# A change to a kernel

A Trainium2 kernel in raw Bass. Each change is traced through the code before it is run; then its result is given, and at the end why.

## The inputs

From the reference program:

~~~python
kernel_name = 'mk_flamingo_gated_d4_seqx_r4_c39a11'
~~~

The reference program's inputs, by name, type and shape:

~~~text
x: float32 [2, 1024, 256]
ctx_1024: float32 [2, 77, 256]
g_xattn: float32 [4]
g_ffn: float32 [4]
L0_ffn_w_gate: float32 [704, 256]
L0_ffn_w_up: float32 [704, 256]
L0_ffn_w_down: float32 [256, 704]
L1_xattn_Wq: float32 [256, 256]
L1_xattn_bq: float32 [256]
L1_xattn_Wk: float32 [256, 256]
L1_xattn_bk: float32 [256]
L1_xattn_Wv: float32 [256, 256]
L1_xattn_bv: float32 [256]
L1_xattn_We: float32 [256, 256]
L1_xattn_be: float32 [256]
L1_ffn_W1: float32 [256, 1024]
L1_ffn_b1: float32 [1024]
L1_ffn_W2: float32 [1024, 256]
L1_ffn_b2: float32 [256]
L2_xattn_ln_gamma: float32 [256]
L2_xattn_ln_beta: float32 [256]
L2_xattn_w_q: float32 [256, 1024]
L2_xattn_w_kv: float32 [256, 2048]
L2_xattn_w_out: float32 [1024, 256]
L2_xattn_b_out: float32 [256]
L2_xattn_gate: float32 [1]
L2_ffn_kernel: float32 [256, 256]
L2_ffn_bias: float32 [256]
L2_ffn_a: float32 [256, 16]
L2_ffn_b: float32 [16, 256]
L3_xattn_Wq: float32 [256, 256]
L3_xattn_bq: float32 [256]
L3_xattn_Wk: float32 [256, 256]
L3_xattn_bk: float32 [256]
L3_xattn_Wv: float32 [256, 256]
L3_xattn_bv: float32 [256]
L3_xattn_Wo: float32 [256, 256]
L3_xattn_bo: float32 [256]
L3_ffn_gate_w: float32 [16, 256]
L3_ffn_w_gate: float32 [16, 256, 128]
L3_ffn_w_up: float32 [16, 256, 128]
L3_ffn_w_down: float32 [16, 128, 256]
L3_ffn_sw_gate: float32 [256, 128]
L3_ffn_sw_up: float32 [256, 128]
L3_ffn_sw_down: float32 [128, 256]
~~~

## The kernel

This version passes the check below. Parts that the changes do not touch are left out, as marked.

~~~python
from contextlib import ExitStack
import concourse.bass as bass
from concourse import mybir
from concourse.alu_op_type import AluOpType as ALU
F32 = mybir.dt.float32
F32R = mybir.dt.float32r
BF16 = mybir.dt.bfloat16
I32 = mybir.dt.int32
ACT = mybir.ActivationFunctionType
AX_X = mybir.AxisListType.X
AX_XY = mybir.AxisListType.XY
RMAX = bass.bass_isa.ReduceOp.max
P = 128
D = 256
KD = D // P
B, S = 2, 1024
T = B * S // P
TB = T // B
SK = 77
H = 16
HK = H * SK
KT = -(-HK // P)
# ... lines 23 to 27 left out
NM1 = 1024 // P
# ... lines 29 to 32 left out
G = 4
GT = T // G
# ... lines 35 to 52 left out
def looped(eng, counts, trips, body):
    starts = [c.n for c, _ in counts]
    with eng.Fori(0, trips) as i:
        for (c, per), start in zip(counts, starts):
            c.base, c.k = start + i * per, 0
        body(i)
        for c, per in counts:
            assert c.k == per, (c.k, per)
    for (c, per), start in zip(counts, starts):
        c.base, c.k = start + trips * per, 0
def has(t):
    return not isinstance(t, int) or 0 <= t < T
def wait(eng, sem, value):
    if not (isinstance(value, int) and value <= 0):
        eng.wait_ge(sem, value)
def pipeline(eng, first, step, counts=(), last=T, ahead=2):
    if not counts:
        for s in range(first, last + 1):
# ... lines 71 to 73 left out
    for s in range(first, 4):
# ... lines 75 to 78 left out
    looped(eng, counts, trips, pair)
    for s in range(4 + 2 * trips, last + 1):
        step(s, s % 2)
def flamingo(nc, x_in, ctx_t, ctx_r, gates, tables, attn_in, bias_rows, fp4_in, ffn1_in, ffn2_in, moe_in,
             v_pairs, out):
    with ExitStack() as stack:
# ... lines 85 to 90 left out
        ident = sb("ident", [P, P])
# ... lines 92 to 102 left out
        b1c = sb("b1c", [P, NM1])
# ... lines 104 to 117 left out
        work, work_at = region("work", 8960)
        def carve(arena, at, shape, dt=F32, rows=P):
# ... lines 120 to 137 left out
        at = [0]
# ... lines 139 to 148 left out
        for l, at in ((3, [2 * B * HK]), (1, [ZONE13_TEMPS])):
# ... lines 150 to 152 left out
        at = [2 * B * HK]
# ... lines 154 to 157 left out
        W2 = carve(early, at, (NM1, D))
# ... lines 159 to 175 left out
        bank = [psum[:, 512 * n:512 * n + 512] for n in range(8)]
        def banks_of(first, n, cols):
            return psum[:, 512 * first:512 * (first + n)].rearrange("p (a b) -> p a b", a=n)[:, :, 0:cols]
# ... lines 179 to 193 left out
        HI_BEFORE = {"W12": 0, "A2": 16, "experts": 16 + T}
# ... lines 195 to 206 left out
        FRONT = ("stat_ready", "rstd_ready", "xn_ready", "tr_filled", "tr_copied")
# ... lines 208 to 212 left out
        a_s[2] = stage_sems("att2", "stat_ready", "rstd_ready", "xn_ready", "x_filled", "x_hi", "x_lo", "s_ready",
                            "max_done", "exp_done", "norm_done", "pt_filled", "pt_copied", "y_ready", "y_read")
        FFN0_VALUES = 4 * 3 + 4 - 2 * 2 + 2
        f_s = {0: stage_sems("ffn0", *FRONT, "gu_ready", "silu_done", "h_done", "m_ready", "r_ready",
                       "nmr_ready", "scaled", "y_ready", "y_read"),
               1: stage_sems("ffn1", *FRONT, "h_ready", "relu_done", "hi_done", "lo_done", "h_used", "x_hi_done", "y_ready", "y_read"),
               2: stage_sems("ffn2", "stat_ready", "rstd_ready", "xn_ready", "x_filled", "x_copied", "y_ready", "y_read"),
# ... lines 220 to 222 left out
        def xt(t):
            return x[:, bass.ds(t * D, D)]
        def ln_stats(dve, t, slot, s, twice=False):
            link(dve, dve.bn_stats(st[:, slot, :], xt(t)))
            settle(dve)
            link(dve, dve.bn_aggr(mv[:, slot, :], st[:, slot, :]))
            mul, add = (1.0 + EPS, EPS * EPS) if twice else (1.0, EPS)
            dve.tensor_scalar(ve[:, slot:slot + 1], mv[:, slot, 1:2], mul, add, ALU.mult,
                              ALU.add).then_inc(s["stat_ready"], 1)
        def ln_root(pool, t, slot, s):
            wait(pool, s["stat_ready"], t + 1)
            pool.tensor_tensor(rstd[:, slot:slot + 1], ve[:, slot:slot + 1], mhalf[:, 0:1],
                               ALU.pow).then_inc(s["rstd_ready"], 1)
        def ln_apply(dve, t, slot, s, dst):
            wait(dve, s["rstd_ready"], t + 1)
            return dve.tensor_scalar(dst, xt(t), mv[:, slot, 0:1], rstd[:, slot:slot + 1], ALU.subtract,
                                     ALU.mult)
        def ln_apply_one(dve, t, slot, s, dst):
            wait(dve, s["rstd_ready"], t + 1)
            shift = small[:, 26 + slot:27 + slot]
            link(dve, dve.tensor_scalar(shift, mv[:, slot, 0:1], rstd[:, slot:slot + 1], 1.0 / D, ALU.mult,
                                        ALU.subtract))
            return dve.tensor_scalar(dst, xt(t), rstd[:, slot:slot + 1], shift, ALU.mult, ALU.subtract)
        def lead_vector(dve, s, twice=False, apply=True):
            for t in range(2):
                ln_stats(dve, t, t, s, twice)
            if apply:
                (ln_apply_one if twice else ln_apply)(dve, 0, 0, s, xn[0]).then_inc(s["xn_ready"], 1)
        def lead_pool(pool, s):
            for t in range(2):
# ... lines 253 to 258 stand in the diff
            at = 0
            for src, rows in blocks:
                n = src.shape[0]
                last = pe.transpose(dst[0:rows, at:at + n], src, ident[0:n, 0:n])
                at += n
            last.then_inc(s["tr_filled"], 1)
            tr.up()
        def take(act, s, tr, dst, rows, cols, banks, shape=None):
            src = bank[banks[tr.odd]][0:rows, 0:cols]
            if shape:
                src = src.rearrange("p (a b) -> p a b", a=shape)
            act.wait_ge(s["tr_filled"], tr.up())
            act.copy(dst, src).then_inc(s["tr_copied"], 1)
        at = [0]
        xn = [carve(work, at, (D,)) for _ in range(2)]
# ... lines 274 to 286 left out
        at = [common]
# ... lines 288 to 297 left out
        at = [2 * D]
        xg_hi = rounded("xg_hi", work_at, at[0], [P, KD, 2 * 512])
        xg_lo = rounded("xg_lo", work_at, at[0] + KD * 1024, [P, KD, 2 * 512])
# ... lines 301 to 304 left out
        at = [2 * D]
# ... lines 306 to 316 left out
        shares = nc.dram_tensor("expert_shares", (G * NE, 512), F32, kind="Internal").ap()
# ... lines 318 to 351 left out
        at = [4 * D]
# ... lines 353 to 391 left out
        def turn_small_queries(pe, dst, l):
            for k in range(KD):
                for j in range(KD):
                    last = pe.transpose(dst[:, k * D + j * P:k * D + (j + 1) * P],
                                        scratch[l]["WqT"][:, j, k * P:(k + 1) * P], ident[:])
            return last
        def take_small_queries(act, src, l):
            return act.copy(Wq[l], src[:, 0:KD * D].rearrange("p (a b) -> p a b", a=KD))
        def project_small_values(pe, dst, l):
            b = scratch[l]
            for bb in range(B):
                cols = dst[0:SK, bb * D:(bb + 1) * D]
                for k in range(KD):
                    pe.matmul(cols, ctxT[:, k, bb * SK:(bb + 1) * SK], b["Wv"][:, k, :],
                              start=bb == 0 and k == 0, stop=False, skip_group_check=True)
                last = pe.matmul(cols, ident[0:SK, 0:SK], b["bv"], start=False, stop=bb == B - 1,
                                 skip_group_check=True)
            return last
        def take_small_values(act, src, l):
            return act.copy(scratch[l]["v"], by_batch(src[0:SK, 0:B * D]))
# ... lines 412 to 416 left out
        def take_wide_values(act, src, t):
            values = by_batch(src[:, 0:B * SK])
            for j in range(2):
                cols = slice((2 * t + j) * SK, (2 * t + j + 1) * SK)
                into = ((v_even[:, :, cols], values),) if t % 2 == 0 else tuple(
                    (v_odd[bb][:, cols], values[:, bb, :]) for bb in range(B))
# ... lines 423 to 429 left out
        def vo_units(t):
            return VO_UNITS if not isinstance(t, int) or 0 <= t - VO_FIRST < B * KT // VO_UNITS else 0
# ... lines 432 to 438 left out
        def take_folded_values(act, src, bb, k):
            return act.copy(VO[:, bb * KT + k, :], src[:, 0:D])
# ... lines 441 to 447 left out
        def turn_wide_queries(pe, dst, t):
            for k in range(KD):
                last = pe.transpose(dst[:, k * P:(k + 1) * P], scratch[2]["Wq"][:, k, t * P:(t + 1) * P], ident[:])
# ... lines 451 to 455 left out
        def take_folded(act, src, m, t):
            return act.copy(by_batch(A[2][:, m, :])[:, :, 2 * t * SK:(2 * t + 2) * SK], by_batch(src[:, 0:2 * B * SK]))
# ... lines 458 to 468 left out
        def key_split_scalar(act, l):
            act.copy(kb_hi[l][:], kb_raw[l]).then_inc(set_s["kb_hi_done"], 1)
# ... lines 471 to 474 left out
        KEY_PARTS = 4
        def key_split_pool(pool, l, n):
            cols = slice(n * B * HK // KEY_PARTS, (n + 1) * B * HK // KEY_PARTS)
            if n == 0:
                pool.wait_ge(set_s["kb_hi_done"], 2)
            pool.tensor_tensor(kb_lo[l][:, cols], kb_raw[l][:, cols], kb_hi[l][:, cols].bitcast(F32),
# ... lines 481 to 523 left out
        def quantise_vector(dve, part):
            s = q_s
            n, stage = part // 4, part % 4
            y, cols = fp4_piece(n)
            nb = cols // QB
            y3 = y.rearrange("p (a b) -> p a b", b=QB)
            sc, inv, m = wsc[:, 0:nb], winv[:, 0:nb], wm[:, 0:cols]
# ... lines 531 to 555 left out
        def turn_gate_up(pe, dst, n, k):
            a, z = FP4_PIECES[n]
            for r in range(a, z):
                last = pe.transpose(dst[:, (r - a) * P:(r - a + 1) * P], raw_gu[:, r, k * P:(k + 1) * P], ident[:])
            return last
        def take_gate_up(act, src, n, k):
            a, z = FP4_PIECES[n]
            return act.copy(wguT[:, k, a * P:z * P], src[:, 0:(z - a) * P])
        def turn_down(pe, dst, kt):
            for j in range(2):
                for rt in range(2):
                    last = pe.transpose(dst[:, j * D + rt * P:j * D + (rt + 1) * P],
                                        raw_d[:, rt, (kt + j) * P:(kt + j + 1) * P], ident[:])
            return last
        def take_down(act, src, kt):
            return act.copy(wdT[:, kt:kt + 2, :], src.rearrange("p (a b) -> p a b", a=2))
# ... lines 572 to 575 left out
        def turn_router(pe, dst):
            for k in range(KD):
                last = pe.transpose(dst[:, k * NE:(k + 1) * NE], wgs[:, k * P:(k + 1) * P], ident[0:NE, 0:NE])
# ... lines 579 to 623 left out
        def expert_place(e):
            return e + NE + 1 - LAST_SPLIT if not isinstance(e, int) or e < LAST_SPLIT else e - LAST_SPLIT
        def weight_parts(w, n):
            if w == "W12" and n % 2 == 0:
                return tuple(a[:, 0:2048].rearrange("p (a b) -> p a b", a=KD)[:, :, n // 2 * P:(n // 2 + 1) * P]
                             for a in (w12_raw, w12_hi, w12_lo))
            if w == "W12":
# ... lines 631 to 636 left out
            return tuple(a[:, bass.ds(at, width)] for a in
                         {"W12": (w12_raw, w12_hi, w12_lo), "A2": (a2_raw, a2_hi, a2_lo),
                          "experts": (ew_raw, ew_hi, ew_lo)}[w])
        def split_scalar(act, w, n):
            raw, hi, _ = weight_parts(w, n)
            act.copy(hi, raw).then_inc(w_hi_done, 1)
# ... lines 643 to 663 left out
        def start_tensor(pe):
            s, tr, un = a_s[0], Count(), Count(set_s["filled"])
            def unit(fill, *args):
                wait(pe, set_s["read"], un.n - 1)
# ... lines 668 to 707 left out
            for t in range(-2, T + 1):
# ... lines 709 to 714 left out
                if has(t + 2):
                    pe.wait_ge(s["xn_ready"], t + 3)
                    transposes(pe, s, tr, [(xn[p][:, k * P:(k + 1) * P], P) for k in range(KD)], TR34)
                    xn_unit = tr.n
                if has(t + 1):
                    pe.wait_ge(s["tr_copied"], last_xn)
                    wait(pe, s["exp_done"], t)
# ... lines 722 to 726 left out
                if has(t - 1):
                    pe.wait_ge(s["tr_copied"], pt_unit)
                    wait(pe, s["y_read"], t - 2)
# ... lines 730 to 737 left out
        def start_scalar(act):
# ... lines 739 to 744 left out
            def setup_units(t):
# ... lines 746 to 758 left out
                if t == 7:
                    unit(lambda act, src: act.copy(b["qcol"], src[:, 0:8]))
# ... lines 761 to 784 left out
                if t == 12:
                    act.wait_ge(ld["bias"], 16)
                    act.copy(brow[:], braw).then_inc(q_s["tables"], 1)
# ... lines 788 to 806 left out
        def start_vector(dve):
            s, tr = a_s[0], Count()
            for t in range(-4, T + 2):
                p = t % 2
                if t == T + 1:
                    lead_vector(dve, f_s[0], apply=False)
# ... lines 813 to 816 left out
                if has(t + 3):
                    wait(dve, s["tr_copied"], tr.n)
                    ln_apply(dve, t + 3, 1 - p, s, xn[1 - p]).then_inc(s["xn_ready"], 1)
                if has(t + 4):
                    if t % 4 == 0:
                        dve.wait_ge(ld[f"x{t // 4 + 1}"], 16)
                    ln_stats(dve, t + 4, p, s)
# ... lines 824 to 853 left out
        def zero_outside(pool, v, first):
            pairs = v[:, :, 0:HK].rearrange("p b (t j) -> p b t j", j=4 * SK)[:, :, :, first * 2 * SK:(first + 1) * 2 * SK]
            pool.memset(pairs, 0.0)
            pool.memset(v[:, :, HK:VP], 0.0).then_inc(set_s["vp_zero"], 1)
        def start_pool(pool):
            s = a_s[0]
            for t in range(T):
                ln_root(pool, t, t % 2, s)
# ... lines 862 to 867 left out
            zero_outside(pool, v_even, 1)
            for v in v_odd:
                zero_outside(pool, v[:, None, :], 0)
            lead_pool(pool, f_s[0])
            end_stage(pool, "pool")
        def att1_pool(pool):
            s = a_s[1]
            for t in range(2, T):
                ln_root(pool, t, t % 2, s)
                n = t - 2
                if n < 8:
# ... lines 879 to 885 stand in the diff
            for t in range(2 * first):
                if not led(t):
                    ln_root(pool, t, t % 2, s)
            with pool.Fori(first, T // 2) as i:
                for p in range(2):
                    ln_root(pool, 2 * i + p, p, s)
                if behind:
                    for p in range(2):
# ... lines 894 to 900 stand in the diff
        def value_items(l):
            return [(g, k, max(tile_heads(k)[0], h0), min(tile_heads(k)[1], h1 - 1))
                    for g, (h0, h1) in enumerate(OUT_BANKS[l]) for k in range(KT)
                    if max(tile_heads(k)[0], h0) <= min(tile_heads(k)[1], h1 - 1)]
        def att_tensor(pe, l):
            s, tr = a_s[l], Count()
            no, nt, vw = len(OUT_BANKS[l]), H * WIDTH[l] // P, VW[l]
            row = {1: 0, 3: 4}[l]
            def scores(t, p, j):
                h0, h1 = SCORE_BANKS[j]
                wait(pe, s["s_read"], 3 * t - 2 + j)
# ... lines 912 to 914 left out
                for k, a, z in parts:
                    for i, (q_, key) in enumerate(three((qT_hi[p], xT_lo[p]), (kb_hi[l], kb_lo[l]))):
                        last = pe.matmul(bank[j][:, (a - h0) * SK:(z - h0) * SK], q_[:, k, :],
                                         key[:, bass.ds(col + (a - h0) * SK, (z - a) * SK)],
# ... lines 919 to 921 left out
            def queries(p, unit):
                pe.wait_ge(s["tr_copied"], unit)
                wait(pe, s["tr_copied"], tr.n - 1)
# ... lines 925 to 932 left out
            def project(t, unit):
                pe.wait_ge(s["tr_copied"], unit)
                wait(pe, s["y_read"], t - 2)
# ... lines 936 to 939 left out
            def values(t, p, units):
                v0 = ((t - 1) // TB) * KT * 3 * vw
                chunks = 0
                for g, k, a, z in value_items(l):
                    mine = [w[1] for w in value_items(l) if w[0] == g]
                    h0, a0 = OUT_BANKS[l][g][0], tile_heads(k)[0]
                    if k == mine[0]:
                        wait(pe, s["on_ready"], no * (t - 1) + g - 1)
                    if k // 4 == chunks:
                        pe.wait_ge(s["tr_copied"], units[chunks])
                        chunks += 1
                    dst = bank[5 + (g + 1 - p) % 2][:, (a - h0) * vw:(z + 1 - h0) * vw]
                    last = pe.matmul(dst, probT[:, k, :],
                                     Vb[l][:, bass.ds(v0 + (k * 3 + a - a0) * vw, (z - a + 1) * vw)],
# ... lines 954 to 956 left out
            def step(t, p):
                if has(t):
                    pe.wait_ge(s["tr_copied"], tr.n)
                if has(t + 1):
                    pe.wait_ge(s["xn_ready"], t + 2)
                    transposes(pe, s, tr, [(xn[1 - p][:, k * P:(k + 1) * P], P) for k in range(KD)], TR34)
# ... lines 963 to 971 left out
                for j in range(3):
                    if has(t) and j == 1:
                        scores(t, p, 2)
                    if has(t - 1):
                        if j == 0 and isinstance(t, int) and t == 1:
# ... lines 977 to 988 left out
                if isinstance(t, int) and t < 1:
# ... lines 990 to 992 left out
        def att_scalar(act, l):
# ... lines 994 to 1000 left out
            def step(t, p):
# ... lines 1002 to 1013 left out
                if l == 3 and (not isinstance(t, int) or 4 <= t < 4 + LAST_SPLIT):
                    split_scalar(act, "experts", t - 4)
                if l == 3 and isinstance(t, int) and t == 3:
# ... lines 1017 to 1019 left out
        def att_vector(dve, l):
# ... lines 1021 to 1024 left out
            def take_query_low(dst, hi):
# ... lines 1026 to 1029 left out
                    last = dve.scalar_tensor_tensor(dst[:, j, :], src[:, j * P:(j + 1) * P], qb[l][:, j:j + 1],
                                                    hi[:, j, :].bitcast(F32), ALU.add, ALU.subtract)
                last.then_inc(s["tr_copied"], 1)
            def step(t, p):
                def shift(j):
                    h0, h1 = SCORE_BANKS[j]
                    n = h1 - h0
                    sc = bank[j][:, 0:n * SK].rearrange("p (h k) -> p h k", h=n)
                    dve.wait_ge(s["s_ready"], 3 * t + j + 1)
                    link(dve, dve.tensor_reduce(mx[:, h0:h1], sc, AX_X, ALU.max))
                    dve.tensor_tensor(prob[p][:, h0 * SK:h1 * SK].rearrange("p (h k) -> p h k", h=n), sc,
# ... lines 1041 to 1048 stand in the diff
                    shift(0)
                if has(t - 2):
                    tr.up()
                for j in range(3 if has(t - 1) else 0):
                    tr.up()
                if has(t):
                    shift(1)
                if has(t + ahead - 1) and not led(t + ahead):
                    q = (p + ahead - 1) % 2
                    ln_apply(dve, t + ahead - 1, q, s, xn[q]).then_inc(s["xn_ready"], 1)
                if has(t):
                    shift(2)
                if has(t + ahead) and not led(t + ahead):
                    ln_stats(dve, t + ahead, (p + ahead) % 2, s)
# ... lines 1063 to 1083 left out
        def att2_tensor(pe):
            s, f = a_s[2], f_s[2]
            def scores(t, p, j):
                h0, h1 = SCORE_BANKS[j]
                wait(pe, s["exp_done"], 3 * t - 2 + j)
                n, col = (h1 - h0) * SK, (t // TB) * HK + h0 * SK
                for i, (x_, a) in enumerate(three((xT_hi[p], xT_lo[p]), A2_PARTS)):
                    for k in range(KD):
                        last = pe.matmul(bank[j][:, 0:n], x_[:, k, :], a[k][0][:, bass.ds(col + a[k][1], n)],
                                         start=i == 0 and k == 0, stop=i == 2 and k == KD - 1)
                last.then_inc(s["s_ready"], 1)
            def turn_probabilities(t, p, j):
                c0, c1 = PT2_CHUNKS[j]
                pe.wait_ge(s["norm_done"], 3 * t + j + 1)
                wait(pe, s["pt_copied"], 3 * t + (0, -1, 1)[j])
                for k in range(c0, c1):
                    last = pe.transpose(bank[PT2_BANKS[j]][:, (k - c0) * P:(k - c0 + 1) * P], prob[p][:, k * P:(k + 1) * P],
                                        ident[:])
                last.then_inc(s["pt_filled"], 1)
            def outputs(t, p):
                wait(pe, s["y_read"], t)
                v0 = (t // TB) * KT * D
                vo = VO.rearrange("p a b -> p (a b)")
                for j, (c0, c1) in enumerate(PT2_CHUNKS):
                    pe.wait_ge(s["pt_copied"], 3 * t + j + 1)
                    for k in range(c0, c1):
                        pe.matmul(bank[6][:, 0:D], probT2[p][:, k, :], vo[:, bass.ds(v0 + k * D, D)],
# ... lines 1111 to 1113 left out
            def turn_second(t):
                pe.wait_ge(f["xn_ready"], t + 1)
                for k in range(KD):
                    last = pe.transpose(x2_bank[:, k * P:(k + 1) * P], xn2[:, k * P:(k + 1) * P], ident[:])
                last.then_inc(f["x_filled"], 1)
            def second(t):
                pe.wait_ge(f["x_copied"], t + 1)
                wait(pe, f["y_read"], t)
# ... lines 1122 to 1125 left out
            def step(t, p):
                for j in range(3):
# ... lines 1128 to 1133 left out
                    if has(t - 1):
                        if j == 2 and isinstance(t, int) and t == 1:
# ... lines 1136 to 1139 left out
                if has(t + 1):
                    pe.wait_ge(s["xn_ready"], t + 2)
                    for k in range(KD):
                        last = pe.transpose(x2_bank[:, k * P:(k + 1) * P], xn[1 - p][:, k * P:(k + 1) * P],
                                            ident[:])
# ... lines 1145 to 1147 left out
                if isinstance(t, int) and t < 1:
# ... lines 1149 to 1152 left out
        def att2_scalar(act):
            s, f = a_s[2], f_s[2]
            nmx = small[:, 32:48]
            def take_probabilities(t, p, j):
                c0, c1 = PT2_CHUNKS[j]
                if j == 0:
                    wait(act, s["y_ready"], t - 1)
                act.wait_ge(s["pt_filled"], 3 * t + j + 1)
                act.copy(probT2[p][:, c0:c1, :], bank[PT2_BANKS[j]][:, 0:(c1 - c0) * P].rearrange("p (a b) -> p a b", a=c1 - c0)
# ... lines 1162 to 1169 left out
            def step(t, p):
                for j in range(3):
                    if has(t - 1):
                        take_probabilities(t - 1, 1 - p, j)
                    if j == 0 and has(t - 3):
                        wait(act, f["y_ready"], t - 3)
                        act.wait_ge(f["x_filled"], t - 2)
                        act.copy(xnT2, x2_bank.rearrange("p (a b) -> p a b", a=KD)).then_inc(f["x_copied"], 1)
                    if j == 2 and has(t + 1):
                        act.wait_ge(s["x_filled"], t + 2)
                        act.copy(xT_hi[1 - p][:], x2_bank.rearrange("p (a b) -> p a b", a=KD)
# ... lines 1181 to 1185 left out
        def att2_vector(dve):
            s, f = a_s[2], f_s[2]
# ... lines 1188 to 1205 left out
            def step(t, p):
                if isinstance(t, int) and t == T + 3:
                    lead_vector(dve, a_s[3])
# ... lines 1209 to 1218 left out
                if has(t - 2):
                    dve.wait_ge(s["y_read"], t - 1)
                    settle(dve)
                    ln_stats(dve, t - 2, 2 + p, f)
                a = t + AHEAD - 1
                if has(a) and not led(a + 1):
                    q = (p + AHEAD - 1) % 2
                    ln_apply_one(dve, a, q, s, xn[q]).then_inc(s["xn_ready"], 1)
# ... lines 1227 to 1230 left out
                if has(a + 1) and not led(a + 1):
                    ln_stats(dve, a + 1, (p + AHEAD) % 2, s, twice=True)
# ... lines 1233 to 1238 left out
                if has(t - 2):
                    wait(dve, f["x_filled"], t - 2)
                    ln_apply(dve, t - 2, 2 + p, f, xn2).then_inc(f["xn_ready"], 1)
# ... lines 1242 to 1245 left out
        def att2_pool(pool):
            s, f = a_s[2], f_s[2]
            for t in range(-1, T + 2):
                if has(t - 2):
                    ln_root(pool, t - 2, 2 + t % 2, f)
                if has(t + AHEAD) and not led(t + AHEAD):
                    ln_root(pool, t + AHEAD, (t + AHEAD) % 2, s)
            lead_pool(pool, a_s[3])
# ... lines 1254 to 1256 left out
        def ffn0_tensor(pe):
            s, tr = f_s[0], Count()
            def step(t, p):
                units = []
                xq_unit = tr.n
                if has(t - 2):
                    if isinstance(t, int) and t == 2:
# ... lines 1264 to 1268 left out
                if has(t + 1):
                    pe.wait_ge(s["tr_copied"], xq_unit)
                    for c in range(4):
                        if c == 0:
                            wait(pe, s["silu_done"], t + 1)
                        if c == 2:
                            wait(pe, s["h_done"], t + 1)
# ... lines 1276 to 1280 left out
                if has(t - 2):
                    wait(pe, s["y_read"], t - 3)
                    for k in range(FP // P):
                        pe.wait_ge(s["tr_copied"], units[k // 4])
# ... lines 1285 to 1290 left out
                if isinstance(t, int) and 0 <= t < 4:
                    if t == 0:
                        pe.wait_ge(ld["small"], 16 * (6 + 4))
                    wait(pe, s["tr_copied"], tr.n - 1)
# ... lines 1295 to 1299 left out
                for i in range(vo_units(t)):
                    wait(pe, s["tr_copied"], tr.n - 1)
# ... lines 1302 to 1305 left out
        def ffn0_scalar(act):
            s, tr = f_s[0], Count()
            def step(t, p):
# ... lines 1309 to 1316 left out
                if has(t + 1):
                    wait(act, s["h_done"], t + 1)
                    act.wait_ge(s["gu_ready"], 2 * t + 3)
                    act.activation(sg, banks_of(0, 2, HALF), ACT.Silu).then_inc(s["silu_done"], 1)
                if has(t + 4):
                    slot = p
                    act.wait_ge(s["nmr_ready"], t + 5)
                    wait(act, s["scaled"], t + 3)
                    act.activation(yq[1 - p][:, 0:D], xt(t + 4), ACT.Identity, bias=nmr[:, slot:slot + 1],
                                   scale=rstd[:, slot:slot + 1]).then_inc(s["xn_ready"], 1)
                if has(t + 2):
                    take(act, s, tr, xnT[p], P, D, TR45, KD)
                if isinstance(t, int) and 0 <= t < 4:
# ... lines 1330 to 1333 left out
                    last.then_inc(s["tr_copied"], 1)
                if isinstance(t, int) and t == 2:
                    act.wait_ge(s["tr_copied"], tr.n)
                    key_split_scalar(act, 3)
                for i in range(vo_units(t)):
                    src = bank[TR45[tr.odd]]
                    act.wait_ge(s["tr_filled"], tr.up())
                    take_folded_values(act, src, *vo_unit(t, i)).then_inc(s["tr_copied"], 1)
# ... lines 1342 to 1344 left out
        def ffn0_vector(dve):
            s, tr = f_s[0], Count()
            def step(t, p):
                if isinstance(t, int) and t == T + 2:
                    lead_vector(dve, a_s[1])
# ... lines 1350 to 1357 left out
                if has(t + 3):
                    dve.wait_ge(s["xn_ready"], t + 4)
# ... lines 1360 to 1370 left out
                if has(t + 5) and not led(t + 5):
                    ln_stats(dve, t + 5, 1 - p, s)
# ... lines 1373 to 1376 left out
                if has(t) or has(t + 3):
# ... lines 1378 to 1380 left out
                    wait(dve, s["tr_copied"], tr.n)
# ... lines 1382 to 1385 left out
                if isinstance(t, int) and 0 <= t < 4:
# ... lines 1387 to 1393 left out
                                             ALU.mult, ALU.mult).then_inc(s["nmr_ready"], 1)
            pipeline(dve, -5, step, [(tr, 6 + 2 * VO_UNITS), (chain_n, 2 * (4 + 2 + 2))], T + 2, 5)
            end_stage(dve, "dve")
        def ffn0_pool(pool):
            s = f_s[0]
            for q in xhq:
                pool.memset(q[:, D + FI:D + FP], 0.0).then_inc(pads_zero, 1)
            def step(t, p):
                if has(t + 5) and not led(t + 5):
                    ln_root(pool, t + 5, 1 - p, s)
# ... lines 1404 to 1426 stand in the diff
                if extra and t % GT == GT - 1:
                    extra(t // GT)
            with pool.Fori(2, G) as g:
                for j in range(GT):
                    ln_root(pool, g * GT + j, j, s)
                    if not extra:
                        split_pool(pool, "A2", g * GT + j - NM1)
                if extra:
                    extra(g)
            if not extra:
                misc_pool(pool)
                for n in range(NM1, T):
                    split_pool(pool, "A2", n)
            if then:
                lead_pool(pool, then)
            end_stage(pool, "pool")
        def ffn1_tensor(pe):
            s, tr = f_s[1], Count()
            for j in range(GT):
                group_transposes(pe, s, tr, j, j)
            def up(g, at, m, first=False):
                if first:
                    pe.wait_ge(w_lo_done, LO_BEFORE["W12"] + 2 * m + 1)
                wait(pe, s["relu_done"], NM1 * g + m - 1)
                passes = [(w, a, k) for w, a in ((w12_hi, xg_hi), (w12_hi, xg_lo), (w12_lo, xg_hi))
                          for k in range(KD)]
                for n, (w, a, k) in enumerate(passes):
                    last = pe.matmul(bank[m % 2][:], w[:, k * 1024 + m * P:k * 1024 + (m + 1) * P],
                                     a[:, k, bass.ds(at, 512)], start=n == 0, stop=n == len(passes) - 1)
                last.then_inc(s["h_ready"], 1)
            def down(g, m, first=False):
                if first:
                    pe.wait_ge(w_lo_done, LO_BEFORE["W12"] + 2 * m + 2)
                pe.wait_ge(s["lo_done"], NM1 * g + m + 1)
                if m == 0:
                    wait(pe, s["y_read"], GT * g)
# ... lines 1463 to 1469 left out
                if m == NM1 - 1:
# ... lines 1471 to 1474 left out
            def group(g, at, front, first=False):
                pe.wait_ge(s["tr_copied"], tr.n)
                for m in range(NM1):
                    up(g, at, m, first)
                    if m >= 2:
                        down(g, m - 2, first)
                    elif not first:
                        down(g - 1, NM1 - 2 + m)
                    if front and 0 < m <= GT:
                        group_transposes(pe, s, tr, g * GT + GT + m - 1, m - 1)
            group(0, 0, True, True)
            pe.wait_ge(w_lo_done, LO_BEFORE["W12"] + 2 * NM1)
            looped(pe, [(tr, GT)], G - 2, lambda i: group(i + 1, i * -512 + 512, True))
            pe.wait_ge(ld["ffn2"], 16 * 4)
            product_ab(pe, bank[2]).then_inc(set_s["filled"], 1)
            group(G - 1, (G - 1) % 2 * 512, False)
            pe.wait_ge(q_s["gw"], 1)
            turn_router(pe, bank[3]).then_inc(set_s["filled"], 1)
            down(G - 1, NM1 - 2)
            down(G - 1, NM1 - 1)
            end_stage(pe, "pe")
        def ffn1_scalar(act):
# ... lines 1497 to 1503 stand in the diff
                wait(act, s["lo_done"], n - 2)
                act.wait_ge(s["h_ready"], n)
                act.activation(rf[m % 2], bank[m % 2][:], ACT.Relu, bias=b1c[:, m:m + 1]).then_inc(s["relu_done"], 1)
# ... lines 1507 to 1544 stand in the diff
                for j in range(GT):
                    t = g * GT + j
                    dve.scalar_tensor_tensor(xt(t), bank[6 + j // 2][:, (j % 2) * D:(j % 2 + 1) * D], tg[:, 5:6],
                                             xt(t), ALU.mult, ALU.add).then_inc(s["y_read"], 1)
            def group(g, next_at, front, first=False):
                for m in range(NM1):
                    if front:
                        side(g + 1, next_at, m)
                    if m == 1 and not first:
                        residual(g - 1)
                    dve.wait_ge(s["hi_done"], NM1 * g + m + 1)
                    dve.tensor_tensor(r_lo[m % 2][:], rf[m % 2], r_hi[m % 2][:].bitcast(F32),
                                      ALU.subtract).then_inc(s["lo_done"], 1)
                    if not front and m == 3:
                        router_scale(dve)
                    if not front and m == 4:
                        quantise_kernel(dve)
                    if not front and m == 5:
                        add_kernel(dve)
            for m in range(NM1):
                side(0, 0, m)
            group(0, 512, True, True)
            misc_first(dve)
            looped(dve, [(chain_n, 2 * GT)], G - 2, lambda i: group(i + 1, i * 512, True))
            group(G - 1, None, False)
            lead_vector(dve, a_s[2], True)
            residual(G - 1)
            end_stage(dve, "dve")
        NU = NE + 1
        XT_AT, LG_AT, BT_AT, Z_AT, SIG_AT, TOP_AT, CT_AT = range(2, 6), 7, 9, 10, 10, 11, 13
        def prev_unit(g, e):
            return NU * g + e + 1 - (1 if e == 0 else 3 if e == 1 else 2)
        def slot(e):
            return 2 if e == NE else e % 2
# ... lines 1579 to 1586 stand in the diff
                if e in XT_AT:
                    t, j = g1 * GT + e - 2, e - 2
                    pe.wait_ge(s["xn_ready"], t + 1)
                    wait(pe, s["tr_copied"], tr.n - min(j, 1))
                    for k in range(KD):
                        last = pe.transpose(xt_bank(j)[:, k * P:(k + 1) * P], xn[j % 2][:, k * P:(k + 1) * P], ident[:])
                    last.then_inc(s["tr_filled"], 1)
                    tr.up()
                if e == LG_AT:
                    pe.wait_ge(s["tr_copied"], tr.n)
                    cols = bass.ds(g1 * 512, 512)
                    passes = [(w, a, k) for w, a in ((gw_hi, x_hi), (gw_hi, x_lo), (gw_lo, x_hi)) for k in range(KD)]
                    for n, (w, a, k) in enumerate(passes):
                        last = pe.matmul(bank[5][0:NE, :], w[:, k, :], a[:, k, cols], start=n == 0,
# ... lines 1601 to 1603 left out
                if e == BT_AT:
                    pe.wait_ge(s["tr_copied"], tr.n)
                    settle(pe, tensor_waits_taken)
                    for j in range(GT):
                        last = pe.transpose(bank[5][:, j * NE:(j + 1) * NE], lgT[:, j * P:(j + 1) * P],
                                            ident[0:NE, 0:NE])
                    last.then_inc(s["tr_filled"], 1)
                    tr.up()
                if e == CT_AT:
                    pe.wait_ge(s["comb_ready"], g1 + 1)
                    pe.wait_ge(s["tr_copied"], tr.n)
                    for j in range(GT):
                        last = pe.transpose(bank[5][0:NE, j * P:(j + 1) * P], comb[:, j, :], ident[:])
                    last.then_inc(s["tr_filled"], 1)
                    tr.up()
            def gate_up(g, e):
                if isinstance(g, int) and g == 0 and e >= LAST_SPLIT:
                    pe.wait_ge(w_lo_done, LO_BEFORE["experts"] + e + 1)
                cols = bass.ds(g * 512, 512)
                for which, freed in ((0, "silu_done"), (1, "u_read")):
                    wait(pe, s[freed], prev_unit(g, e))
                    passes = [(w, a, k) for w, a in ((ew_hi, x_hi), (ew_hi, x_lo), (ew_lo, x_hi)) for k in range(KD)]
                    for n, (w, a, k) in enumerate(passes):
                        last = pe.matmul(bank[2 * which + e % 2][:], weights(w, e, which, k), a[:, k, cols],
                                         start=n == 0, stop=n == len(passes) - 1)
                last.then_inc(s["gu_ready"], 1)
            def down(g, e, ends=False):
                pe.wait_ge(s["h_ready"], NU * g + e + 1)
                if e == 0:
                    wait(pe, s["y_read"], GT * g)
# ... lines 1634 to 1643 left out
            def group(g, front, first=False):
                for e in range(NU):
                    if not (first and e < 2):
                        gate_up(g, e)
                    if e >= 2:
                        down(g, e - 2)
                    elif not first:
                        down(g - 1, NE - 1 + e)
                    if front:
                        side(g + 1, e)
# ... lines 1654 to 1658 left out
            group(0, True, True)
            looped(pe, [(tr, 7)], G - 2, lambda i: group(i + 1, True))
            group(G - 1, False)
            down(G - 1, NE - 1)
            down(G - 1, NE, True)
            end_stage(pe, "pe")
        def moe_scalar(act):
            s, tr = f_s[3], Count()
            def side(g1, e):
                if e in XT_AT:
                    t = g1 * GT + e - 2
                    act.wait_ge(s["tr_filled"], tr.up())
                    act.copy(x_hi[:, :, bass.ds(t * P, P)], xt_bank(e - 2).rearrange("p (a b) -> p a b", a=KD)
                             ).then_inc(s["x_hi_done"], 1)
                if e == LG_AT:
                    act.wait_ge(s["tr_filled"], tr.up())
                    act.copy(lgT, bank[5][0:NE, :]).then_inc(s["tr_copied"], 1)
                if e == BT_AT:
                    act.wait_ge(s["tr_filled"], tr.up())
                    act.copy(lg, bank[5][:, 0:GT * NE].rearrange("p (a b) -> p a b", a=GT)
                             ).then_inc(s["tr_copied"], 1)
                if e == SIG_AT:
                    act.wait_ge(s["z_ready"], g1 + 1)
                    act.activation(lg, lg, ACT.Sigmoid).then_inc(s["sig_done"], 1)
                if e == CT_AT:
                    act.wait_ge(s["tr_filled"], tr.up())
                    act.copy(combT, bank[5][0:NE, :]).then_inc(s["tr_copied"], 1)
            def unit(g, e):
                n = NU * g + e + 1
                wait(act, s["h_done"], prev_unit(g, e))
# ... lines 1689 to 1691 left out
                wait(act, s["h_used"], n - (3 if e < 2 else NU if e == NE else 2))
                act.copy(h_hi[slot(e)][:], hf[e % 2]).then_inc(s["hi_done"], 1)
            def group(g, front, first=False):
                for e in range(NU):
                    unit(g, e)
                    if front:
                        side(g + 1, e)
                    if first and e < NU - LAST_SPLIT:
                        split_scalar(act, "experts", LAST_SPLIT + e)
            for e in range(NU):
                side(0, e)
            group(0, True, True)
            looped(act, [(tr, 7)], G - 2, lambda i: group(i + 1, True))
            group(G - 1, False)
            end_stage(act, "act")
        def moe_vector(dve):
            s = f_s[3]
            link(dve, dve.tensor_copy(gw_hi[:], gwT[:]))
            dve.tensor_tensor(gw_lo[:], gwT[:], gw_hi[:].bitcast(F32), ALU.subtract).then_inc(s["gw_ready"], 1)
            def side(g1, e):
                if e - 1 in XT_AT:
                    t = g1 * GT + e - 3
                    cols = bass.ds(t * P, P)
# ... lines 1715 to 1721 stand in the diff
                    link(dve, dve.scalar_tensor_tensor(n2, mv[:, :, 1], float(D), rstd[:], ALU.mult, ALU.mult))
                    link(dve, dve.tensor_tensor(n2, n2, rstd[:], ALU.mult))
                    dve.tensor_scalar(n2, n2, 1e-24, None, ALU.max).then_inc(s["n2_ready"], 1)
                if e == Z_AT:
                    dve.wait_ge(s["rn_ready"], g1 + 1)
                    dve.wait_ge(s["tr_copied"], 7 * g1 + 6)
                    dve.tensor_tensor(lg, lg, small[:, 4:8, None].to_broadcast([P, GT, NE]),
                                      ALU.mult).then_inc(s["z_ready"], 1)
                if e == TOP_AT:
                    dve.wait_ge(s["sig_done"], g1 + 1)
# ... lines 1732 to 1745 left out
            def unit(g, e, between, first=False):
# ... lines 1747 to 1756 left out
                if e == 1 and not first:
# ... lines 1758 to 1771 left out
            def group(g, front, first=False):
                for e in range(NU):
                    unit(g, e, lambda: side(g + 1, e) if front else None, first)
            for e in range(NU):
                side(0, e)
            group(0, True, True)
            looped(dve, [(chain_n, 2 * GT + 2 + 6)], G - 2, lambda i: group(i + 1, True))
            group(G - 1, False)
            residual(G - 1, True)
            end_stage(dve, "dve")
        def moe_sync(sp):
            s = f_s[3]
# ... lines 1784 to 1788 left out
            for g in range(G):
                sp.wait_ge(s["tr_copied"], 7 * g + 7)
# ... lines 1791 to 1803 left out
        def moe_pool_extra(pool):
            s = f_s[3]
            def extra(g):
                wait(pool, s["n2_ready"], g + 1)
# ... lines 1808 to 1811 left out
        def _(sp):
# ... lines 1813 to 1817 left out
            sp.dma_start(ident[:], tables["ident"]).then_inc(ld["ctx"], 16)
# ... lines 1819 to 1848 left out
            sp.wait_ge(f_s[0]["tr_copied"], FFN0_VALUES)
# ... lines 1850 to 1862 left out
            sp.wait_ge(ld["out"], 16 * (G - 1 + GT))
# ... lines 1864 to 1895 left out
        def _(pool):
# ... lines 1897 to 1911 left out
            roots_groups(pool, f_s[1], {t: [("W12", 2 * t), ("W12", 2 * t + 1)] for t in range(NM1)},
                         then=a_s[2])
            zero_pads(pool)
            att2_pool(pool)
            roots_pool(pool, a_s[3], f_s[3], "experts", 4, LAST_SPLIT)
            roots_groups(pool, f_s[3], {2 * GT - 1: [("experts", n) for n in range(LAST_SPLIT, NE + 1)]},
                         moe_pool_extra(pool))
def kernel(**inputs):
# ... lines 1920 to 1937 left out
    first = np.array([tile_heads(t)[0] for t in range(KT)])
    slot = pair // SK - first[:, None]
# ... lines 1940 to 1945 left out
    tables = {
        "ident": dram("ident_in", np.eye(P, dtype=np.float32)),
# ... lines 1948 to 1999 left out
~~~

## The check

Each version is built for the chip and then run in the instruction-level simulator with its race detector on. The run must end, and the outputs must be finite and agree with the reference within bounds. A version can fail by a data race, a semaphore race, a deadlock, NaN or inf, wrong values, a read of memory that it has not written, or a refusal by the build. The simulator fills memory that was never written with NaN and refuses most reads of bytes that still belong to an earlier tile.

## Change 1, to the kernel above

~~~diff
--- before.py
+++ after.py
@@ -253,6 +253,16 @@
                 ln_root(pool, t, t, s)
         def led(t):
             return isinstance(t, int) and t < 2
+        def lead_group_vector(dve, s, first):
+            if first:
+                for t in range(GT):
+                    ln_stats(dve, t, t, s)
+            else:
+                for t in range(2):
+                    ln_apply(dve, t, t, s, xn[t]).then_inc(s["xn_ready"], 1)
+        def lead_group_pool(pool, s):
+            for t in range(GT):
+                ln_root(pool, t, t, s)
         def transposes(pe, s, tr, blocks, banks):
             wait(pe, s["tr_copied"], tr.n - 1)
             dst = bank[banks[tr.odd]]
@@ -879,7 +889,7 @@
                     value_blocks(pool, 3, n)
                 elif n < 8 + KEY_PARTS:
                     key_split_pool(pool, 3, n - 8)
-            lead_pool(pool, f_s[1])
+            lead_group_pool(pool, f_s[1])
             end_stage(pool, "pool")
         def roots_pool(pool, s, then, behind=None, start=0, pieces=0):
             first = start // 2 + 1 if behind else 1
@@ -894,7 +904,7 @@
                         split_pool(pool, behind, 2 * i + p - start - 2)
             for n in range(T - start - 2, pieces) if behind else ():
                 split_pool(pool, behind, n)
-            lead_pool(pool, then)
+            (lead_group_pool if then is f_s[3] else lead_pool)(pool, then)
             end_stage(pool, "pool")
         def three(a, b):
             return (a[0], b[0]), (a[0], b[1]), (a[1], b[0])
@@ -1041,8 +1051,8 @@
                                       mx[:, h0:h1, None].to_broadcast([P, n, SK]),
                                       ALU.subtract).then_inc(s["s_read"], 1)
                 ahead = AHEAD
-                if isinstance(t, int) and t == T + 1:
-                    lead_vector(dve, f_s[l])
+                if isinstance(t, int) and t >= T:
+                    lead_group_vector(dve, f_s[l], t == T)
                 if has(t + 1):
                     tr.up()
                 if has(t):
@@ -1404,23 +1414,24 @@
             pipeline(pool, -3, step, [(Count(), 0)], T + 1, 5)
             lead_pool(pool, a_s[1])
             end_stage(pool, "pool")
-        TR5 = (5, 5)
+        def xt_bank(j):
+            return bank[4 + j % 2][:, 0:D]
         def group_transposes(pe, s, tr, t, j):
             pe.wait_ge(s["xn_ready"], t + 1)
-            wait(pe, s["tr_copied"], tr.n)
+            wait(pe, s["tr_copied"], tr.n - 1)
             for k in range(KD):
-                last = pe.transpose(bank[5][:, k * P:(k + 1) * P], xn[j % 2][:, k * P:(k + 1) * P], ident[:])
+                last = pe.transpose(xt_bank(j)[:, k * P:(k + 1) * P], xn[j % 2][:, k * P:(k + 1) * P], ident[:])
             last.then_inc(s["tr_filled"], 1)
             tr.up()
         def group_front_vector(dve, s, j, t0):
-            if j < GT:
+            if j < GT and not (isinstance(t0, int) and t0 == 0):
                 ln_stats(dve, t0 + j, j, s)
             if j > 0:
                 t = t0 + j - 1
                 ln_apply(dve, t, j - 1, s, xn[(j - 1) % 2]).then_inc(s["xn_ready"], 1)
         def roots_groups(pool, s, behind, extra=None, then=None):
             for t in range(2 * GT):
-                if not led(t):
+                if t >= GT:
                     ln_root(pool, t, t % GT, s)
                 for w, n in behind.get(t, ()):
                     split_pool(pool, w, n)
@@ -1497,7 +1508,7 @@
             s, tr = f_s[1], Count()
             def take_tile(at, j):
                 act.wait_ge(s["tr_filled"], tr.up())
-                act.copy(xg_hi[:, :, bass.ds(at + j * P, P)], bank[5][:, 0:D].rearrange("p (a b) -> p a b", a=KD)
+                act.copy(xg_hi[:, :, bass.ds(at + j * P, P)], xt_bank(j).rearrange("p (a b) -> p a b", a=KD)
                          ).then_inc(s["x_hi_done"], 1)
             def unit(g, m):
                 n = NM1 * g + m + 1
@@ -1507,38 +1518,39 @@
                 wait(act, s["h_used"], n - 2)
                 act.wait_ge(s["relu_done"], n)
                 act.copy(r_hi[m % 2][:], rf[m % 2]).then_inc(s["hi_done"], 1)
-            def group(g, next_at, front, pieces=()):
+            def group(g, next_at, front, pieces=lambda m: ()):
                 for m in range(NM1):
                     unit(g, m)
                     if front and 0 < m <= GT:
                         take_tile(next_at, m - 1)
-                    for n in pieces[m:m + 1]:
-                        split_scalar(act, "A2", n)
+                    for w, n in pieces(m):
+                        split_scalar(act, w, n)
             act.wait_ge(ld["late"], 32)
-            for n in range(NM1):
+            for n in range(2):
                 split_scalar(act, "W12", n)
             for j in range(GT):
                 take_tile(0, j)
-            for n in range(NM1, 2 * NM1):
+            for n in range(2, NM1):
                 split_scalar(act, "W12", n)
-            group(0, 512, True, range(NM1))
-            looped(act, [(tr, GT)], G - 2, lambda i: group(i + 1, i * 512, True))
+            group(0, 512, True, lambda m: [("W12", NM1 + n) for n in (2 * m, 2 * m + 1) if m < NM1 // 2])
+            looped(act, [(tr, GT)], G - 2,
+                   lambda i: group(i + 1, i * 512, True, lambda m: [("A2", i * GT + m)] if m < GT else ()))
             act.wait_ge(set_s["filled"], START_UNITS + 1)
             act.copy(W2f, bank[2].rearrange("p (a b) -> p a b", a=KD)).then_inc(set_s["read"], 1)
-            group(G - 1, None, False, range(NM1, 2 * NM1))
+            group(G - 1, None, False, lambda m: [("A2", NM1 + m)])
             act.wait_ge(set_s["filled"], START_UNITS + 2)
             act.copy(gwT[:], bank[3][:, 0:KD * NE].rearrange("p (a b) -> p a b", a=KD))
             end_stage(act, "act")
         def ffn1_vector(dve):
             s = f_s[1]
             def side(g1, at, m):
-                if m <= GT and not (isinstance(g1, int) and g1 == 0 and m < 2):
+                if m <= GT and not (isinstance(g1, int) and g1 == 0 and m < 3):
                     group_front_vector(dve, s, m, g1 * GT)
                 if 2 <= m < GT + 2:
                     j = m - 2
                     cols = bass.ds(at + j * P, P)
                     dve.wait_ge(s["x_hi_done"], g1 * GT + j + 1)
-                    dve.tensor_tensor(xg_lo[:, :, cols], bank[5][:, 0:D].rearrange("p (a b) -> p a b", a=KD),
+                    dve.tensor_tensor(xg_lo[:, :, cols], xt_bank(j).rearrange("p (a b) -> p a b", a=KD),
                                       xg_hi[:, :, cols].bitcast(F32), ALU.subtract).then_inc(s["tr_copied"], 1)
             def residual(g):
                 dve.wait_ge(s["y_ready"], g + 1)
@@ -1579,8 +1591,6 @@
         def weights(part, e, which, k=0):
             at = expert_place(e) * EW + which * KD * EH
             return part[:, at:at + D] if which == 2 else part[:, at + k * EH:at + (k + 1) * EH]
-        def xt_bank(j):
-            return bank[4 + j % 2][:, 0:D]
         def moe_tensor(pe):
             s, tr = f_s[3], Count()
             def side(g1, e):
@@ -1715,7 +1725,7 @@
                     dve.wait_ge(s["x_hi_done"], t + 1)
                     dve.tensor_tensor(x_lo[:, :, cols], xt_bank(e - 3).rearrange("p (a b) -> p a b", a=KD),
                                       x_hi[:, :, cols].bitcast(F32), ALU.subtract).then_inc(s["tr_copied"], 1)
-                if e <= GT and not (isinstance(g1, int) and g1 == 0 and e < 2):
+                if e <= GT and not (isinstance(g1, int) and g1 == 0 and e < 3):
                     group_front_vector(dve, s, e, g1 * GT)
                 if e == GT + 1:
                     n2 = small[:, 0:GT]
~~~

### Trace

1. Hunks in order, with P=128, T=16, GT=4, G=4, NM1=8.
- `lead_group_vector` / `lead_group_pool`: stats for tiles 0..3 into slots 0..3 of st, mv, ve; roots into rstd slots 0..3; applies of tiles 0,1 into xn[0], xn[1].
- `att1_pool`, `roots_pool`: group lead toward f_s[1] and f_s[3].
- `att_vector`: lead at t==T (stats) and at later int steps (applies).
- `xt_bank` moved up; ffn1 transposes alternate banks 4 and 5; wait lowered to `tr.n - 1`.
- `group_front_vector`, `roots_groups`: group 0 stats and roots dropped.
- `ffn1_scalar`: reads via `xt_bank`; W12 and A2 high splits reordered.
- `ffn1_vector`, `moe_vector`: skip m<3 or e<3 for group 0; x_lo from `xt_bank`.

2. Lead counts. Step T gives stat_ready 4; pool gives rstd_ready 4; step T+1 gives xn_ready 2. In ffn1, `side(0,0,m)` calls the front at m=3 (j=3: no stats since t0 is int 0, apply tile 2, slot 2, xn[0]) and m=4 (apply tile 3, slot 3, xn[1]). That makes xn_ready 4. Group 1 starts with t0=4, so its stats return; stat_ready reaches 8 and so on to 16. Pool: `if t >= GT` roots 4..7, then the Fori roots 8..15. Each tile gets one stat, one root and one apply. The same holds in moe with e.

3. Does `t >= T` fire more than twice? The call of `pipeline` in att_vector is left out. The printed `has(t - 2)` needs steps to T+1, and the old lead stood at t == T+1. Another printed lead, in ffn0 at T+2, is at that pipeline's last step. Nothing printed gives a step T+2 here, and a third call is not supported by any shown line.

4. Is slot state overwritten under a reader at step T? The last attention `ln_apply`, tile 15, is at t = T+1-AHEAD under `has(t + ahead - 1)`. At step T that guard is false for AHEAD at least 1, and the code's look-ahead names imply so; AHEAD's own line is left out. That apply waits rstd_ready 16, so pool has read ve for every attention tile. Pool's new rstd writes wait f_s stat_ready, which rises from a DVE op behind that apply in the strict FIFO of VectorE. Slots 2,3 have no attention reader. The x tiles 0..3 have long since had their updates by step 16. Closed.

5. Is xn[1] free at T+1? Its last attention reader is PE's transpose of tile 15, at PE step 14 with `xn[1 - p]`. DVE's `shift(2)` at t=15 waits `s_ready` of 48, raised by a PE matmul issued after it; the Trainium skill's tensor engine page says MATMULs complete in program order, transposes being MATMULs. Closed for xn[0] (tile 14) too.

6. xn reuse in ffn1 group 0. Tile 2 goes into xn[0] at m=3; m=2 already ran x_lo of tile 0, which waits x_hi_done 1, hence after the transpose. Tile 3 at m=4 follows x_lo of tile 1 (x_hi_done 2) at m=3. In moe the x_lo branch stands before the front in `side`, so e=3 waits x_hi_done 1 and then writes xn[0]. In group 1, tile 4 at m=1 follows x_hi_done 3 taken at m=4 of the prior round. Holds.

7. Banks. Transpose n (counting from 0) waits tr_copied ≥ n-1, so units 0..n-2 are released, and n-2 is the previous owner of the bank since GT is even. tr_copied is raised by DVE's x_lo, which waits for ACT's x_hi on the same bank, so both readers are done. Who else uses bank 4 in ffn1? `up` uses 0,1; the residual reads 6,7; product_ab uses 2 and turn_router 3. The matmul lines of `down` are left out, but residual names its banks. Attention used 4 through TR34; `project` waits tr_copied for its unit, and `values` for its chunks, before PE leaves the stage. The bank collision rule (different engines in one bank) is therefore kept.

8. Order of w_hi_done. HI_BEFORE needs W12 0..15, A2 0..15, then experts from 32. New ACT order: W12 0,1; tiles 0..3; W12 2..7; group 0 at m=0..3 emits 8,9 / 10,11 / 12,13 / 14,15; loop i=0 emits A2 0..3, i=1 emits 4..7; group 3 emits 8..15. Totals 16 and 16, in order. The register-valued piece index goes to the `bass.ds(at, width)` return, which pool's loop already uses with a register index; the computation of `at` is left out.

9. Could the interleaving deadlock at the start? ACT's tiles 0..3 need roots 0..3, now made in the attention stage, so they no longer wait behind W12 splits on pool. PE's `up(0,0)` needs W12 piece 0 low: ACT has issued 0,1. `up(0,1)` to `up(0,3)` need pieces 2,4,6: issued before group 0. `up(0,4)` needs piece 8, which ACT issues after unit(0,0), whose h_ready is 1. Pool reaches piece 8 after root 4, which needs stats of tile 4 at DVE's m=0 in group 0. No loop.

10. Group 0 later. Tile 4 needs root 4 (behind W12 0..7). Tile 5 needs root 5 behind 8,9 (ACT m=0), taken at ACT m=2. Tile 6 needs root 6 behind 10,11 (ACT m=1), taken at m=3. Tile 7 needs root 7 behind 12,13 (m=2), taken at m=4. `up(0,5)`, `up(0,6)`, `up(0,7)` need 10, 12, 14 from m=1, 2, 3. Every dependence points backward in ACT's order.

11. Group 1, loop i=0. Pool order is root 8, A2 0, root 9, A2 1, root 10, A2 2, root 11, A2 3. Root 8 needs only W12 15 before it (group 0, m=3). Tile 9, taken at ACT m=2, needs A2 0 high from m=0; tile 10 at m=3 needs A2 1 from m=1, emitted after taking tile 8; tile 11 at m=4 needs A2 2 from m=2. i=1: root 12 needs A2 3 from the previous trip's m=3. Group 3 emits A2 8..15 and pool's tail consumes them after `misc_pool`. No cycle.

12. Do PE reads of weight highs still have a guard? `up` and `down` in group 0 wait w_lo_done by piece (2m+1, 2m+2), low follows high in pool, and later groups wait for 16. The wait on `ld["late"]` is taken at the stage's start, still ahead of every split.

13. Loop counts. ffn1's chain_n per trip is 2·GT from four stats; loops only cover g1 ≥ 2, so all four stats remain. moe's is likewise unaffected. ACT's and PE's tr counts stay at GT. `n2` in moe reads all four mv and rstd slots: slots 2,3 hold tiles 2,3, whose rstd was waited for by the applies at e=3,4.

14. Weighing: no fault found. The riskiest access is the reuse of banks 4/5 with the lowered wait, closed by `wait(pe, s["tr_copied"], tr.n - 1)` against DVE's increment after x_hi_done; next is the W12 interleaving, closed by step 10. The remaining doubt lies in the omitted attention pipeline call. The forecast is that it passes.

Verdict before the run: it passes the check (chance of passing: 85 in 100).

### Result

The version passed the check.

## Why change 1 passed

A near version failed with a data race:

~~~text
RaceCondition: Single-core race (core 0)
WRITE(work) without proper synchronization with prior op READ(work) which is PE instruction #1326, but this WRITE is only synchronized with PE instructions through #1323.
Prior Instruction I-2299 :  PE Matmult wait:S[ffn1_xn_ready]>=2 out=[dt.float32@psum_set+2560:[[4096, 128], [1, 128]]] in=[dt.float32@ident_set:[[128, 128], [1, 128]], dt.float32@work_set+256:[[8960, 128], [1, 128]]] start_tensor_calc=True stop_tensor_calc=True is_transpose=True tile_size=(128, 128) tile_position=(0, 0) 
[cut]
~~~

From that version to this one:

~~~diff
--- before.py
+++ after.py
@@ -1545,5 +1545,5 @@
             s = f_s[1]
             def side(g1, at, m):
-                if m <= GT and not (isinstance(g1, int) and g1 == 0 and m < 2):
+                if m <= GT and not (isinstance(g1, int) and g1 == 0 and m < 3):
                     group_front_vector(dve, s, m, g1 * GT)
                 if 2 <= m < GT + 2:
@@ -1726,5 +1726,5 @@
                     dve.tensor_tensor(x_lo[:, :, cols], xt_bank(e - 3).rearrange("p (a b) -> p a b", a=KD),
                                       x_hi[:, :, cols].bitcast(F32), ALU.subtract).then_inc(s["tr_copied"], 1)
-                if e <= GT and not (isinstance(g1, int) and g1 == 0 and e < 2):
+                if e <= GT and not (isinstance(g1, int) and g1 == 0 and e < 3):
                     group_front_vector(dve, s, e, g1 * GT)
                 if e == GT + 1:
~~~

The riskiest place is the hand-over of tiles 0 and 1. The lead now runs `ln_apply(dve, t, t, s, xn[t])` for both, so `xn_ready` is 2 before the feed-forward stage begins. `group_front_vector` at j applies tile j-1, so group 0 must start at j=3. The lines `g1 == 0 and m < 3` and `g1 == 0 and e < 3` ensure that.

With `m < 2`, `side(0, 0, 2)` applied tile 1 again, into `xn[1]`, before its own `x_hi_done` wait. No earlier VectorE wait in that stage covered the transpose of tile 1.

The message names that read: `ffn1_xn_ready>=2`, `work_set+256` (`xn[1]`, since D is 256) and PSUM offset 2560, which is 5·512, bank 5. The write is likely the second apply; the message does not print its instruction. The rule, from message and code, is that a rewrite must be ordered after PE's read.

Before the change the lead applied only tile 0, so `m < 2` was right and j=2 made tile 1's only apply. The extra increment would also let tile 2's transpose start at count 3, before its apply (not run). With `e < 2`, the mixture-of-experts stage repeats the apply at e=2 (not run).

Now `xn[0]` is rewritten at m=3, after m=2 waits for `x_hi_done` 1.

On a chip. No chip run of this version is shown, and a pass in the simulator leaves that open.

The trace in hindsight. The forecast was right. Step 2 decided it: it starts group 0's front at m=3, gives each tile one apply and counts `xn_ready` to 4; step 6 closes the reuse of `xn[0]` and `xn[1]`. The near run confirms that these counts matter.

Step 4 is false in "tile 15, is at t = T+1-AHEAD": `t + ahead - 1` equals 15 at t = T-AHEAD. Its conclusion stands.

Step 14 ranked the bank reuse as riskiest and did not name the second apply. Step 3 rested on the left-out `pipeline` call, step 4 on AHEAD's left-out value, and step 7 on the left-out matmuls of `down`. The pass settles these three doubts for the simulator only.

To carry over. When a lead-in takes over one more tile's apply, check that the consumer's skip bound moves with it, and count each tile's writes and ready increments so that no buffer is rewritten while PE still reads it.
